# Whole-kernel program order on all five engines, per-pair x loads, first four pairs mixed from their own attention, FFN weights and PSUM split into separate tiles

A Trainium2 kernel in Tile, reviewed for correctness before it was run.

## The reference

~~~python
import numpy as np
import jax
import jax.numpy as jnp
def _softmax(x, axis=-1):
    return jax.nn.softmax(x, axis=axis)
def _gelu(x):
    return jax.nn.gelu(x, approximate=True)
def _silu(x):
    return jax.nn.silu(x)
def _sigmoid(x):
    return jax.nn.sigmoid(x)
def _layernorm(x, axis=-1, eps=1e-05):
    m = jnp.mean(x, axis=axis, keepdims=True)
    v = jnp.var(x, axis=axis, keepdims=True)
    return (x - m) / jnp.sqrt(v + eps)
def _scatter_add(tgt, idx, src, axis=0):
    return tgt.at[idx].add(src)
def _segment_sum(src, seg, n):
    return jax.ops.segment_sum(src, seg, n)
kernel_name = 'mk_adaln_ffn_d2_seqx_r4_dd6d52'
def setup_inputs(seed: int=0):
    np.random.seed(seed)
    _w = jnp.asarray
    def _rec_inputs():
        import jax
        import jax.numpy as jnp
        _rk = jax.random.key(seed)
        x = -0.000125 + 0.9999 * jax.random.normal(jax.random.fold_in(_rk, 1), (128, 64, 1024), jnp.float32)
        _lenS = 64 - jax.random.randint(jax.random.fold_in(_rk, 7), (128,), 0, max(1, 64 // 4) + 1, jnp.int32)
        _lenS2 = 64 - jax.random.randint(jax.random.fold_in(_rk, 8), (128,), 0, max(1, 64 // 4) + 1, jnp.int32)
        cond_128 = 0.0061147 + 1.02565 * jax.random.normal(jax.random.fold_in(_rk, 11), (128, 128), jnp.float32)
        fside_S_0 = -0.022604 + 0.987366 * jax.random.normal(jax.random.fold_in(_rk, 12), (64,), jnp.float32)
        return (x, cond_128, fside_S_0)
    x, cond_128, fside_S_0 = _rec_inputs()
    def _L0_cond_setup():
        import jax, jax.numpy as jnp
        import numpy as np
        K = 8
        T = 1.0
        D_EMBD = 128
        IN_C = 64
        OUT_C = 64
        BS = 32
        H = 1024
        HID = 128
        key = jax.random.key(seed)
        ks = jax.random.split(key, 10)
        s = lambda fan_in: 1.0 / np.sqrt(fan_in)
        return {'x': jax.random.normal(ks[0], (BS, IN_C, H), dtype=jnp.float32), 'embedding': jax.random.normal(ks[1], (BS, D_EMBD), dtype=jnp.float32), 'W0': jax.random.normal(ks[2], (D_EMBD, HID), dtype=jnp.float32) * s(D_EMBD), 'b0': jnp.zeros((HID,), dtype=jnp.float32), 'W1': jax.random.normal(ks[3], (HID, HID), dtype=jnp.float32) * s(HID), 'b1': jnp.zeros((HID,), dtype=jnp.float32), 'W2': jax.random.normal(ks[4], (HID, K), dtype=jnp.float32) * s(HID), 'b2': jnp.zeros((K,), dtype=jnp.float32), 'weight': jax.random.normal(ks[5], (K, OUT_C, IN_C, 1), dtype=jnp.float32) * s(IN_C), 'bias_k': jax.random.normal(ks[6], (K, OUT_C), dtype=jnp.float32) * 0.1}
    _L0_cond_all = _L0_cond_setup()
    _L0_cond_in = {k: v for k, v in _L0_cond_all.items() if k in ('W0', 'b0', 'W1', 'b1', 'W2', 'b2', 'weight', 'bias_k')}
    del _L0_cond_all
    def _L0_ffn_setup():
        import jax, jax.numpy as jnp
        import numpy as np
        D_OUT, D_IN, RANK = (1024, 1024, 128)
        BATCH, SEQ = (4, 512)
        key = jax.random.key(seed)
        kx, ka, kb, kc = jax.random.split(key, 4)
        x = jax.random.normal(kx, (BATCH, SEQ, D_IN), dtype=jnp.float32)
        A = jax.random.normal(ka, (D_OUT, RANK), dtype=jnp.float32) * (1.0 / np.sqrt(RANK))
        B = jax.random.normal(kb, (D_IN, RANK), dtype=jnp.float32) * (1.0 / np.sqrt(D_IN))
        bias = jax.random.normal(kc, (D_OUT,), dtype=jnp.float32)
        return {'x': x, 'A': A, 'B': B, 'bias': bias}
    _L0_ffn_all = _L0_ffn_setup()
    _L0_ffn_in = {k: v for k, v in _L0_ffn_all.items() if k in ('A', 'B', 'bias')}
    del _L0_ffn_all
    def _L1_cond_setup():
        import jax, jax.numpy as jnp
        import numpy as np
        from jax import lax
        N, C_IN, L = (32, 64, 1024)
        C_OUT, K, GROUPS = (64, 9, 4)
        C_DIM, PAD, STRIDE = (128, 4, 1)
        key = jax.random.key(seed)
        k1, k2, k3, k4, k5 = jax.random.split(key, 5)
        x = jax.random.normal(k1, (N, C_IN, L), dtype=jnp.float32)
        c = jax.random.normal(k2, (N, C_DIM), dtype=jnp.float32)
        weight = jax.random.normal(k3, (C_OUT, C_IN // GROUPS, K), dtype=jnp.float32)
        c_weight = jax.random.normal(k4, (C_OUT, C_DIM), dtype=jnp.float32)
        bias = jax.random.normal(k5, (C_OUT,), dtype=jnp.float32)
        return {'x': x, 'c': c, 'weight': weight, 'c_weight': c_weight, 'bias': bias}
    _L1_cond_all = _L1_cond_setup()
    _L1_cond_in = {k: v for k, v in _L1_cond_all.items() if k in ('weight', 'c_weight')}
    del _L1_cond_all
    def _L1_ffn_setup():
        import jax, jax.numpy as jnp
        import numpy as np
        NUM_EXPERTS = 4
        HIDDEN = 1024
        RANK = 8
        ALPHA = 8.0
        SCALE = ALPHA / RANK
        key = jax.random.key(seed)
        ks = jax.random.split(key, 6)
        B, T, H, E, R = (4, 1024, HIDDEN, NUM_EXPERTS, RANK)
        x = jax.random.normal(ks[0], (B, T, H), dtype=jnp.float32)
        W_up = jax.random.normal(ks[1], (H, H), dtype=jnp.float32) / np.sqrt(H)
        gate_w = jax.random.normal(ks[2], (E, H), dtype=jnp.float32) / np.sqrt(H)
        expert_bias = jnp.zeros((E,), dtype=jnp.float32)
        lora_A = jax.random.normal(ks[3], (E, R, H), dtype=jnp.float32) / np.sqrt(H)
        lora_B = jax.random.normal(ks[4], (E, H, R), dtype=jnp.float32) * 0.01
        return {'x': x, 'W_up': W_up, 'gate_w': gate_w, 'expert_bias': expert_bias, 'lora_A': lora_A, 'lora_B': lora_B}
    _L1_ffn_all = _L1_ffn_setup()
    _L1_ffn_in = {k: v for k, v in _L1_ffn_all.items() if k in ('W_up', 'gate_w', 'expert_bias', 'lora_A', 'lora_B')}
    del _L1_ffn_all
    return {'x': x, 'cond_128': cond_128, 'fside_S_0': fside_S_0, 'L0_cond_W0': _L0_cond_in['W0'], 'L0_cond_b0': _L0_cond_in['b0'], 'L0_cond_W1': _L0_cond_in['W1'], 'L0_cond_b1': _L0_cond_in['b1'], 'L0_cond_W2': _L0_cond_in['W2'], 'L0_cond_b2': _L0_cond_in['b2'], 'L0_cond_weight': _L0_cond_in['weight'], 'L0_cond_bias_k': _L0_cond_in['bias_k'], 'L0_ffn_A': _L0_ffn_in['A'], 'L0_ffn_B': _L0_ffn_in['B'], 'L0_ffn_bias': _L0_ffn_in['bias'], 'L1_cond_weight': _L1_cond_in['weight'], 'L1_cond_c_weight': _L1_cond_in['c_weight'], 'L1_ffn_W_up': _L1_ffn_in['W_up'], 'L1_ffn_gate_w': _L1_ffn_in['gate_w'], 'L1_ffn_expert_bias': _L1_ffn_in['expert_bias'], 'L1_ffn_lora_A': _L1_ffn_in['lora_A'], 'L1_ffn_lora_B': _L1_ffn_in['lora_B']}
def reference(x, cond_128, fside_S_0, L0_cond_W0, L0_cond_b0, L0_cond_W1, L0_cond_b1, L0_cond_W2, L0_cond_b2, L0_cond_weight, L0_cond_bias_k, L0_ffn_A, L0_ffn_B, L0_ffn_bias, L1_cond_weight, L1_cond_c_weight, L1_ffn_W_up, L1_ffn_gate_w, L1_ffn_expert_bias, L1_ffn_lora_A, L1_ffn_lora_B):
    import jax
    import jax.numpy as jnp
    def _L0_cond_ref(x, embedding, W0, b0, W1, b1, W2, b2, weight, bias_k):
        import jax, jax.numpy as jnp
        import numpy as np
        K = 8
        T = 1.0
        D_EMBD = 128
        IN_C = 64
        OUT_C = 64
        BS = 32
        H = 1024
        HID = 128
        h = jax.nn.gelu(embedding @ W0 + b0, approximate=False)
        h = jax.nn.gelu(h @ W1 + b1, approximate=False)
        att = jax.nn.softmax((h @ W2 + b2) / T, axis=-1)
        agg_w = jnp.einsum('bk,koi->boi', att, weight[..., 0])
        agg_b = att @ bias_k
        out = jnp.einsum('boi,bih->boh', agg_w, x) + agg_b[:, :, None]
        return out
    def _L0_ffn_ref(x, A, B, bias):
        import jax, jax.numpy as jnp
        import numpy as np
        D_OUT, D_IN, RANK = (1024, 1024, 128)
        BATCH, SEQ = (4, 512)
        weight = A @ B.T
        out = jnp.einsum('bsd,od->bso', x, weight) + bias
        return out
    def _L1_cond_ref(x, c, weight, c_weight, bias):
        import jax, jax.numpy as jnp
        import numpy as np
        from jax import lax
        N, C_IN, L = (32, 64, 1024)
        C_OUT, K, GROUPS = (64, 9, 4)
        C_DIM, PAD, STRIDE = (128, 4, 1)
        out = lax.conv_general_dilated(x, weight, window_strides=(STRIDE,), padding=[(PAD, PAD)], dimension_numbers=('NCH', 'OIH', 'NCH'), feature_group_count=GROUPS)
        ctx = jnp.einsum('nd,od->no', c, c_weight)
        out = out + ctx[:, :, None] + bias[None, :, None]
        return out
    def _L1_ffn_ref(x, W_up, gate_w, expert_bias, lora_A, lora_B):
        import jax, jax.numpy as jnp
        import numpy as np
        NUM_EXPERTS = 4
        HIDDEN = 1024
        RANK = 8
        ALPHA = 8.0
        SCALE = ALPHA / RANK
        B, T, H = x.shape
        E = gate_w.shape[0]
        x_flat = x.reshape(-1, H)
        logits = x_flat @ gate_w.T + expert_bias
        top1 = jnp.argmax(logits, axis=-1)
        one_hot = jax.nn.one_hot(top1, E, dtype=x_flat.dtype)
        base_out = jnp.einsum('bth,oh->bto', x, W_up)
        z = jnp.einsum('nh,erh->ner', x_flat, lora_A)
        d = jnp.einsum('ner,ehr->neh', z, lora_B) * SCALE
        delta = jnp.einsum('neh,ne->nh', d, one_hot)
        return base_out + delta.reshape(B, T, H)
    x = x + _L0_ffn_ref(_L0_cond_ref(x, cond_128, L0_cond_W0, L0_cond_b0, L0_cond_W1, L0_cond_b1, L0_cond_W2, L0_cond_b2, L0_cond_weight, L0_cond_bias_k), L0_ffn_A, L0_ffn_B, L0_ffn_bias)
    x = x + _L1_ffn_ref(_L1_cond_ref(x, cond_128, L1_cond_weight, L1_cond_c_weight, fside_S_0), L1_ffn_W_up, L1_ffn_gate_w, L1_ffn_expert_bias, L1_ffn_lora_A, L1_ffn_lora_B)
    return x
_drawn_inputs = setup_inputs
def setup_inputs(seed=0):
    import zlib
    import numpy as np
    out = dict(_drawn_inputs(seed))
    spreads = {'L0_cond_b0': (0.0, 0.8),
     'L0_cond_b1': (0.0, 0.55),
     'L0_cond_b2': (0.0, 0.526),
     'L1_ffn_expert_bias': (0.0, 0.8)}
    factors = {'L0_cond_bias_k': 2.669}
    for name, (base, spread) in spreads.items():
        noise = np.random.default_rng([zlib.crc32(name.encode()), seed]).standard_normal(out[name].shape)
        drawn = base * np.exp(spread * noise) if base else spread * noise
        out[name] = jnp.asarray(drawn.astype(out[name].dtype))
    for name, factor in factors.items():
        out[name] = (out[name] * factor).astype(out[name].dtype)
    return out
~~~

## The kernel before

This version passed the check below.

~~~python
from contextlib import ExitStack
import numpy as np
import concourse.bass as bass
import concourse.tile as tile
from concourse import mybir
from concourse.masks import make_identity
from concourse._compat import with_exitstack
F32 = mybir.dt.float32
AF = mybir.ActivationFunctionType
ALU = mybir.AluOpType
AX = mybir.AxisListType
PSUM = bass.MemoryType.PSUM
P = 128
NB, CH, L = 128, 64, 1024
NPAIR = NB // 2
GP = 2
NG = NPAIR // GP
NC = L // P
Q = 8
GC = 16
NGC = CH // GC
BG = 2 * NGC
PAD = 4
E, R = 4, 8
ER = E * R
GL = E + ER
COLS = ((0, 340), (340, 342), (682, 342))
NX = 3
NBD = 3
PK = tuple(np.cumsum([0, P, P, 1, 1, P, 8, 8, CH, CH, E]).tolist())
PE = mybir.EngineType.PE
@with_exitstack
def block(ctx: ExitStack, tc: tile.TileContext, a: dict, out: bass.AP):
    nc = tc.nc
    const = ctx.enter_context(tc.tile_pool(name="const", bufs=1))
    xpool = ctx.enter_context(tc.tile_pool(name="xpool", bufs=3))
    xtp = ctx.enter_context(tc.tile_pool(name="xtp", bufs=2))
    ps = ctx.enter_context(tc.tile_pool(name="ps", bufs=4, space=PSUM))
    psb = ctx.enter_context(tc.tile_pool(name="psb", bufs=1, space=PSUM))
    ps1 = ctx.enter_context(tc.tile_pool(name="ps1", bufs=1, space=PSUM))
    xbp = ctx.enter_context(tc.tile_pool(name="xbp", bufs=2))
    x1d = ctx.enter_context(tc.tile_pool(name="x1d", bufs=NX, space=bass.MemoryType.DRAM))
    bcp = ctx.enter_context(tc.tile_pool(name="bcp", bufs=3))
    z0p = ctx.enter_context(tc.tile_pool(name="z0p", bufs=2))
    cvp = ctx.enter_context(tc.tile_pool(name="cvp", bufs=1))
    ytp = ctx.enter_context(tc.tile_pool(name="ytp", bufs=2))
    sp = ctx.enter_context(tc.tile_pool(name="sp", bufs=2))
    dram = ctx.enter_context(tc.tile_pool(name="dram", bufs=1, space=bass.MemoryType.DRAM))
    def bank(name):
        return ps.tile([P, 512], F32, tag="bank", name=name)
    def loaded(name, shape, src=None, pool=const, eng=nc.sync):
        t = pool.tile(shape, F32, tag=name, name=name)
        eng.dma_start(t, a[name] if src is None else src)
        return t
    ident = const.tile([P, P], F32, name="ident")
    make_identity(nc, ident)
    xs, xts, bds, bcs = {}, {}, {}, {}
    def load_x(g, pairs=(0, GP), eng=nc.gpsimd):
        if pairs[0] == 0:
            xts[g] = xtp.tile([P, GP, NC, P], F32, tag="xt", name=f"xt{g}")
            xs[g] = xpool.tile([P, GP, L], F32, tag="x", name=f"x{g}")
        here = slice(*pairs)
        rows = slice(g * GP + pairs[0], g * GP + pairs[1])
        eng.dma_start(xts[g][:, here], a["xt"][rows].rearrange("t p c r -> p t c r"))
        eng.dma_start(xs[g][:, here], a["x"][rows].rearrange("t r l -> r t l"))
    BD = []
    for i in range(NBD):
        t = const.tile([P, GP, 2, CH], F32, name=f"bd{i}")
        nc.vector.memset(t, 0.0)
        BD.append(t)
    pk = const.tile([P, PK[-1]], F32, name="pk")
    nc.sync.dma_start(pk[:, : PK[4]], a["pk"][:, : PK[4]])
    nc.sync.dma_start(pk[:, PK[4] :], a["pk"][:, PK[4] :])
    condT, w0, b0, b1, w1, w2, b2, cwT, fs, ebias = (pk[:, f:t] for f, t in zip(PK, PK[1:]))
    warm = const.tile([P, 1], F32, name="warm")
    nc.vector.memset(warm, 0.0)
    nc.scalar.activation(warm, warm, AF.Gelu)
    bt = loaded("B", [P, NC, P])
    load_x(0, (0, 1), nc.sync)
    wk = loaded("wk", [P, 8, 2, CH], eng=nc.scalar)
    at = loaded("AT", [P, L])
    fbias = loaded("ffn_bias", [P, L], a["ffn_bias"].unsqueeze(0).partition_broadcast(P), eng=nc.scalar)
    bk = loaded("bias_k", [8, CH])
    ws = loaded("ws", [P, NGC, 2, P], eng=nc.scalar)
    wa = loaded("wa", [P, 2, 512])
    lb = loaded("lb", [3 * ER, COLS[1][1]])
    wup = const.tile([P, NC, GL + L], F32, name="wup")
    def load_wup(k):
        first, n = COLS[k]
        cols = slice(first + GL if k else 0, first + GL + n)
        nc.gpsimd.dma_start(wup[:, :, cols], a["wup"][:, :, cols])
    X = []
    for i in range(NX):
        t = cvp.tile([P, BG, P + 1], F32, tag=f"X{i}", name=f"X{i}")
        nc.gpsimd.memset(t[0 : P // 2, :, 0:1], 0.0)
        nc.gpsimd.memset(t[P // 2 : P, :, P : P + 1], 0.0)
        X.append(t)
    att = const.tile([P, 4, 32], F32, name="att")
    nc.gpsimd.memset(att, 0.0)
    ones = const.tile([P, P], F32, name="ones")
    nc.gpsimd.memset(ones, 1.0)
    rank = const.tile([P, E], F32, name="rank")
    for e in range(E):
        nc.gpsimd.memset(rank[:, e : e + 1], float(E - e))
    sel = const.tile([P, GP, CH, 2], F32, name="sel")
    nc.vector.tensor_copy(
        sel, ident[:, : 2 * GP].rearrange("p (t b) -> p t b", b=2).unsqueeze(2).to_broadcast([P, GP, CH, 2])
    )
    aggd = dram.tile([NB, CH, CH], F32, name="aggd")
    smalld = dram.tile([NB, 2, CH], F32, name="smalld")
    def load_cond(g):
        if g:
            bds[g] = BD[g % NBD]
            for b in range(2):
                nc.sync.dma_start(
                    bds[g].rearrange("(r two) t b o -> two r t b o", two=2)[b, :, :, b, :],
                    aggd.rearrange("(t two) r o -> two r t o", two=2)[b, :, g * GP : (g + 1) * GP],
                )
        bcs[g] = bcp.tile([P, GP, 2, 2, CH], F32, tag="bc", name=f"bc{g}")
        nc.sync.dma_start(
            bcs[g].rearrange("p t b k o -> p (t b k o)"),
            smalld[2 * g * GP : 2 * (g + 1) * GP]
            .rearrange("b k o -> (b k o)")
            .unsqueeze(0)
            .partition_broadcast(P),
        )
    def mlp(w, h, b, name):
        p = bank(f"p{name}")
        nc.tensor.matmul(p[:, :NB], w, h, start=True, stop=True)
        o = const.tile([P, NB], F32, tag=name, name=name)
        nc.scalar.activation(o, p[:, :NB], AF.Gelu, bias=b)
        return o
    def condition():
        h = mlp(w1, mlp(w0, condT, b0, "h0"), b1, "h1")
        p = bank("plogit")
        nc.tensor.matmul(p[:, :8], h, w2, start=True, stop=True)
        lg = const.tile([P, 8], F32, name="lg0")
        nc.vector.tensor_tensor(lg, p[:, :8], b2, ALU.add)
        nmx = const.tile([P, 1], F32, name="nmx")
        nc.vector.tensor_reduce(nmx, lg, AX.X, ALU.max, negate=True)
        ex = const.tile([P, 8], F32, name="ex")
        nc.scalar.activation(ex, lg, AF.Exp, bias=nmx)
        sm = const.tile([P, 1], F32, name="sm")
        nc.vector.tensor_reduce(sm, ex, AX.X, ALU.add)
        rs = const.tile([P, 1], F32, name="rs")
        nc.vector.reciprocal(rs, sm)
        nc.vector.tensor_scalar(att[:, :, :8], ex.unsqueeze(1).to_broadcast([P, 4, 8]), rs, None, ALU.mult)
        bred = const.tile([P, P], F32, name="bred")
        nc.vector.tensor_reduce(bred, bt.rearrange("p c k -> p k c"), AX.X, ALU.add)
        p = bank("pbsum")
        nc.tensor.matmul(p[:8, :P], ones[:, :8], bred, start=True, stop=True)
        nc.tensor.matmul(p[:, P : P + 1], bred, ones[:, :1], start=True, stop=True)
        bs8 = const.tile([8, P], F32, name="bs8")
        nc.scalar.copy(bs8, p[:8, :P])
        nc.scalar.copy(bsum, p[:, P : P + 1])
        p = bank("pattx")
        for t in range(GP):
            nc.tensor.matmul(
                p[:, t * 8 : (t + 1) * 8],
                sel[:, t].rearrange("p o b -> p (o b)"),
                att[:, 0, :8],
                start=True,
                stop=True,
            )
        attx = const.tile([P, GP, 8], F32, name="attx")
        nc.vector.tensor_copy(attx, p[:, : GP * 8].rearrange("p (t k) -> p t k", t=GP))
        p = bank("pattT")
        nc.tensor.transpose(p[:, :P], att.rearrange("p j k -> p (j k)"), ident)
        nc.scalar.copy(attT, p[:, :P])
        mv = const.tile([8, GP, 2, CH], F32, name="mv")
        nc.gpsimd.tensor_tensor(
            mv,
            attT[:8, : 2 * GP].rearrange("k (t b) -> k t b", b=2).unsqueeze(3).to_broadcast([8, GP, 2, CH]),
            bk.unsqueeze(1).unsqueeze(1).to_broadcast([8, GP, 2, CH]),
            ALU.mult,
        )
        bds[0] = const.tile([P, GP, 2, CH], F32, name="bd_first")
        for t in range(GP):
            for k in range(8):
                if k == 0:
                    nc.vector.tensor_scalar(bds[0][:, t], wk[:, k], attx[:, t, k : k + 1], None, ALU.mult)
                else:
                    nc.vector.scalar_tensor_tensor(
                        bds[0][:, t], wk[:, k], attx[:, t, k : k + 1], bds[0][:, t], ALU.mult, ALU.add
                    )
        return bs8, mv
    attT = const.tile([P, NB], F32, name="attT")
    bsum = const.tile([P, 1], F32, name="bsum")
    def condition_rest():
        p = bank("psmall")
        nc.tensor.matmul(p[:, :CH], attT[:8, :], bk, start=True, stop=True)
        nc.tensor.matmul(p[:, CH : 2 * CH], condT, cwT, start=True, stop=True)
        small = const.tile([NB, 2, CH], F32, name="small")
        nc.scalar.copy(small[:, 0], p[:, :CH])
        nc.vector.tensor_tensor(small[:, 1], p[:, CH : 2 * CH], fs, ALU.add)
        return small
    def agg_all():
        agg = const.tile([NB, 4, 2, 512], F32, name="agg")
        for h in range(2):
            ps4 = [bank(f"pagg{h}_{j}") for j in range(4)]
            for j in range(4):
                rows = slice(32 * j, 32 * (j + 1))
                nc.tensor.matmul(ps4[j], attT[rows, :], wa[rows, h], start=True, stop=True)
            for j in range(4):
                if j % 2:
                    nc.scalar.copy(agg[:, j, h], ps4[j])
                else:
                    nc.vector.tensor_copy(agg[:, j, h], ps4[j])
        return agg
    xbs, z0s, yts, opened = {}, {}, {}, {}
    def layer0_in(pr):
        x, xt = xs[pr // GP][:, pr % GP, :], xts[pr // GP]
        pxb = bank(f"pxb{pr}")
        for c in range(NC):
            nc.tensor.matmul(pxb[:, :P], xt[:, pr % GP, c, :], bt[:, c, :], start=(c == 0), stop=(c == NC - 1))
        xb = xbp.tile([P, P], F32, tag="xb", name=f"xb{pr}")
        nc.scalar.copy(xb, pxb[:, :P])
        xbs[pr] = xb
        nc.gpsimd.tensor_tensor(x, x, fbias, ALU.add)
    def layer0_mix(pr, first=None):
        g, t = pr // GP, pr % GP
        pz = bank(f"pz{pr}")
        nc.tensor.matmul(
            pz[:, :P], xbs.pop(pr), bds[g][:, t].rearrange("p b o -> p (b o)"), start=True, stop=not first
        )
        z0 = z0p.tile([P, P], F32, tag="z0", name=f"z0_{pr}")
        to = z0.rearrange("k (o b) -> k b o", b=2)
        pzv = pz[:, :P].rearrange("k (b o) -> k b o", b=2)
        if first:
            bs8, mv = first
            nc.tensor.matmul(pz[:, :P], bs8, mv[:, t].rearrange("k b o -> k (b o)"), start=False, stop=True)
            nc.scalar.copy(to, pzv)
        else:
            nc.vector.scalar_tensor_tensor(to, bcs[g][:, t, :, 0, :], bsum, pzv, ALU.mult, ALU.add)
        z0s[pr] = z0
    def layer0_out(pr, cond=None):
        x, z0 = xs[pr // GP][:, pr % GP, :], z0s.pop(pr)
        xt = X[pr % NX]
        d = x1d.tile([Q, P, P], F32, tag="x1d", name=f"x1d{pr}")
        dv = d.rearrange("q (c g) m -> (q c) g m", g=BG)
        h = P // 2
        for hf in range(2):
            cols = slice(hf * 512, (hf + 1) * 512)
            qs = slice(hf * Q // 2, (hf + 1) * Q // 2)
            pd = bank(f"pd{pr}_{hf}")
            nc.tensor.matmul(pd, z0, at[:, cols], start=True, stop=True)
            nc.vector.tensor_tensor(x[:, cols], pd, x[:, cols], ALU.add)
            nc.sync.dma_start(
                d[qs].rearrange("q r m -> r q m"), x[:, cols].rearrange("r (q m) -> r q m", m=P)
            )
        if cond is not None:
            nc.sync.dma_start(smalld, cond)
        nc.sync.dma_start(xt[h:, :, :P], dv[:h])
        nc.sync.dma_start(xt[:h, :, 1 : P + 1], dv[h:])
    def conv(pr, batches=(0, 1)):
        xt = X[pr % NX]
        if 0 in batches:
            yts[pr] = ytp.tile([P, Q, P], F32, tag="yt", name=f"yt{pr}")
        yt = yts[pr]
        for b in batches:
            pc = bank(f"pc{pr}_{b}")
            for g in range(NGC):
                for s in range(2):
                    nc.tensor.matmul(
                        pc[:, g * P : (g + 1) * P],
                        xt[:, 2 * g + b, s : s + P],
                        ws[:, g, s, :],
                        start=(s == 0),
                        stop=(s == 1),
                    )
            nc.vector.tensor_tensor(
                yt.rearrange("m q (o g two) -> m two g q o", two=2, g=NGC)[:, b],
                pc.rearrange("m (g q o) -> m g q o", g=NGC, q=Q),
                bcs[pr // GP][:, pr % GP, b, 1, :]
                .rearrange("m (g o) -> m g o", g=NGC)
                .unsqueeze(2)
                .to_broadcast([P, NGC, Q, GC]),
                ALU.add,
            )
    def ffn_in(pr):
        yt = yts.pop(pr)
        pb = psb.tile([P, 3, 512], F32, tag="base", name=f"pb{pr}")
        opened[pr] = pb, ffn_bank(pr, pb, 0, yt)
        ffn_bank(pr, pb, 1, yt)
        ffn_turn(pr)
        ffn_bank(pr, pb, 2, yt)
    def ffn_bank(pr, pb, k, yt):
        x = xs[pr // GP][:, pr % GP, :]
        first, n = COLS[k]
        of = 0 if k == 0 else GL
        for c in range(NC):
            nc.tensor.matmul(
                pb[:, k, : GL - of + n],
                yt[:, c, :],
                wup[:, c, of + first : GL + first + n],
                start=(c == 0),
                stop=(c == NC - 1 and k == 0),
            )
        if k:
            return
        lg = sp.tile([P, E], F32, tag="lg", name=f"lg{pr}")
        nc.vector.tensor_tensor(lg, pb[:, 0, :E], ebias, ALU.add)
        mx = sp.tile([P, 1], F32, tag="mx", name=f"mx{pr}")
        nc.vector.tensor_reduce(mx, lg, AX.X, ALU.max)
        sc = sp.tile([P, E], F32, tag="sc", name=f"sc{pr}")
        nc.vector.scalar_tensor_tensor(sc, lg, mx, rank, ALU.is_equal, ALU.mult)
        ms = sp.tile([P, 1], F32, tag="ms", name=f"ms{pr}")
        nc.vector.tensor_reduce(ms, sc, AX.X, ALU.max)
        oh = sp.tile([P, E], F32, tag="oh", name=f"oh{pr}")
        nc.vector.tensor_scalar(oh, sc, ms, None, ALU.is_equal)
        zm = sp.tile([P, 3, E, R], F32, tag="zm", name=f"zm{pr}")
        for k in range(3):
            nc.vector.tensor_tensor(
                zm[:, k],
                pb[:, 0, E:GL].rearrange("p (e r) -> p e r", e=E),
                oh.unsqueeze(2).to_broadcast([P, E, R]),
                ALU.mult,
            )
        n = COLS[0][1]
        nc.vector.tensor_tensor(x[:, :n], pb[:, 0, GL:GL + n], x[:, :n], ALU.add)
        return zm
    def ffn_turn(pr):
        pb, zm = opened[pr]
        pzt = ps1.tile([3 * ER, P], F32, tag="zt", name=f"pzt{pr}")
        nc.tensor.transpose(pzt, zm.rearrange("p k e r -> p (k e r)"), ident)
        zt = sp.tile([3 * ER, P], F32, tag="zts", name=f"zt{pr}")
        nc.scalar.copy(zt, pzt)
        opened[pr] = pb, zt
    def ffn_out(pr):
        x = xs[pr // GP][:, pr % GP, :]
        pb, zt = opened.pop(pr)
        pl = bank(f"pl{pr}")
        for k, (first, n) in enumerate(COLS):
            rows = slice(k * ER, (k + 1) * ER)
            to = pb[:, k, :n] if k else pl[:, :n]
            nc.tensor.matmul(to, zt[rows, :], lb[rows, :n], start=(k == 0), stop=True)
        n = COLS[0][1]
        nc.vector.tensor_tensor(x[:, :n], pl[:, :n], x[:, :n], ALU.add)
        xv = x[:, n:].rearrange("p (k c) -> p k c", k=2)
        nc.vector.tensor_tensor(xv, pb[:, 1:, : COLS[1][1]], xv, ALU.add)
        nc.sync.dma_start(out[pr], x)
    with tc.manual_schedule(engines={PE, mybir.EngineType.Pool, mybir.EngineType.SP}):
        first = condition()
        layer0_in(0)
        load_wup(0)
        load_x(0, (1, 2))
        load_wup(1)
        load_wup(2)
        load_x(1)
        layer0_mix(0, first)
        small = condition_rest()
        layer0_out(0, small)
        load_cond(0)
        agg = agg_all()
        layer0_in(1)
        layer0_mix(1, first)
        layer0_out(1)
        conv(0)
        nc.sync.dma_start(aggd.rearrange("b i o -> b (i o)"), agg.rearrange("b j h n -> b (j h n)"))
        load_cond(1)
        for pr in range(NPAIR):
            g = pr // GP
            ahead, more = pr + 2, pr + 1 < NPAIR
            if pr % GP == 0 and g + 2 < NG:
                load_x(g + 2)
                load_cond(g + 2)
            ffn_in(pr)
            ffn_out(pr)
            if ahead < NPAIR:
                layer0_in(ahead)
            if more:
                conv(pr + 1, (0,))
            if ahead < NPAIR:
                layer0_mix(ahead)
            if more:
                conv(pr + 1, (1,))
            if ahead < NPAIR:
                layer0_out(ahead)
            if pr % GP == GP - 1:
                del xs[g], xts[g], bds[g], bcs[g]
def _by_rows(v):
    v = v.reshape(2, NGC, GC, *v.shape[2:])
    return np.moveaxis(v, (2, 1, 0), (0, 1, 2)).reshape(P, *v.shape[3:])
def _by_channel(w, axis):
    return np.take(w, np.arange(CH).reshape(NGC, GC).T.ravel(), axis)
def _phased(w):
    return w.reshape(*w.shape[:-1], P, Q).swapaxes(-1, -2).reshape(w.shape)
def _rows(w):
    n = w.shape[0]
    return _phased(w).T.reshape(Q, P, n).transpose(1, 0, 2)
def _banks(w):
    n = COLS[1][1]
    return np.concatenate([np.pad(w[:, f : f + k], ((0, 0), (0, n - k))) for f, k in COLS])
def _taps(w):
    ws = np.zeros((Q, GC, NGC, 2, Q, GC), w.dtype)
    for g in range(NGC):
        own = w[g * GC : (g + 1) * GC]
        for s in range(2):
            for p in range(Q):
                for q in range(Q):
                    k = Q * s + p - q
                    if 0 <= k < w.shape[2]:
                        ws[p, :, g, s, q, :] = own[:, :, k].T
    return ws.reshape(P, NGC, 2, P)
def kernel(**inputs):
    import concourse.bacc as bacc
    from concourse.bass_utils import run_bass_kernel_spmd
    i = {k: np.asarray(v) for k, v in inputs.items()}
    x = _phased(np.stack([_by_rows(i["x"][2 * t : 2 * t + 2]) for t in range(NPAIR)]))
    w = _by_channel(_by_channel(i["L0_cond_weight"][..., 0], 1), 2).transpose(2, 0, 1)[..., None]
    lora_a = i["L1_ffn_lora_A"].reshape(ER, L)
    arrays = {
        "x": x,
        "xt": x.reshape(NPAIR, P, NC, P).transpose(0, 3, 2, 1),
        "pk": np.concatenate(
            [
                i["cond_128"].T,
                i["L0_cond_W0"],
                i["L0_cond_b0"][:, None],
                i["L0_cond_b1"][:, None],
                i["L0_cond_W1"],
                i["L0_cond_W2"],
                np.tile(i["L0_cond_b2"], (P, 1)),
                i["L1_cond_c_weight"].T,
                np.tile(i["fside_S_0"], (P, 1)),
                np.tile(i["L1_ffn_expert_bias"], (P, 1)),
            ],
            1,
        ),
        "wk": np.stack(
            [np.pad(w, ((0, 0),) * 3 + ((b, 1 - b),)) for b in range(2)], 1
        ).reshape(P, 8, CH, 2).swapaxes(2, 3),
        "wa": np.pad(
            w[..., 0].swapaxes(0, 1).reshape(8, 4, 1024).swapaxes(0, 1), ((0, 0), (0, 24), (0, 0))
        ).reshape(P, 2, 512),
        "bias_k": _by_channel(i["L0_cond_bias_k"], 1),
        "AT": _phased(i["L0_ffn_A"].T),
        "B": _rows(i["L0_ffn_B"].T),
        "ffn_bias": _phased(i["L0_ffn_bias"]),
        "ws": _taps(i["L1_cond_weight"]),
        "wup": np.concatenate(
            [_rows(np.concatenate([i["L1_ffn_gate_w"], lora_a])), _phased(_rows(i["L1_ffn_W_up"]))], -1
        ),
        "lb": _banks(_phased(i["L1_ffn_lora_B"].transpose(0, 2, 1).reshape(ER, L))),
    }
    arrays = {k: np.ascontiguousarray(v) for k, v in arrays.items()}
    nc = bacc.Bacc("TRN2", target_bir_lowering=False, num_devices=1)
    aps = {
        k: nc.dram_tensor(f"in_{k}", v.shape, mybir.dt.from_np(v.dtype), kind="ExternalInput").ap()
        for k, v in arrays.items()
    }
    out = nc.dram_tensor("out", (NPAIR, P, L), F32, kind="ExternalOutput").ap()
    with tile.TileContext(nc) as tc:
        block(tc, aps, out)
    r = run_bass_kernel_spmd(nc, [{f"in_{k}": v for k, v in arrays.items()}], core_ids=[0])
    got = r.results[0]["out"].reshape(NPAIR, GC, NGC, 2, Q, P)
    return np.ascontiguousarray(got.transpose(0, 3, 2, 1, 5, 4)).reshape(NB, CH, L)
~~~

## The change

The change shortens the start-up of the two-layer kernel and fixes the instruction order on every engine instead of only PE, Pool and SP. Inputs are loaded one pair at a time, four pairs ahead. The first `FIRST = 4` pairs build their mixing matrix and bias term directly from the attention rows, so the full aggregation and its DRAM round trip can move to trip 1. The up-projection weights become three tiles, and its first PSUM bank becomes a tile of its own, so the routing work on that bank is separate from the other two.

~~~diff
--- before.py
+++ after.py
@@ -26,16 +26,16 @@
 GL = E + ER
 COLS = ((0, 340), (340, 342), (682, 342))
 NX = 3
 NBD = 3
+FIRST = 4
 PK = tuple(np.cumsum([0, P, P, 1, 1, P, 8, 8, CH, CH, E]).tolist())
-PE = mybir.EngineType.PE
 @with_exitstack
 def block(ctx: ExitStack, tc: tile.TileContext, a: dict, out: bass.AP):
     nc = tc.nc
     const = ctx.enter_context(tc.tile_pool(name="const", bufs=1))
-    xpool = ctx.enter_context(tc.tile_pool(name="xpool", bufs=3))
-    xtp = ctx.enter_context(tc.tile_pool(name="xtp", bufs=2))
+    xpool = ctx.enter_context(tc.tile_pool(name="xpool", bufs=7))
+    xtp = ctx.enter_context(tc.tile_pool(name="xtp", bufs=4))
     ps = ctx.enter_context(tc.tile_pool(name="ps", bufs=4, space=PSUM))
     psb = ctx.enter_context(tc.tile_pool(name="psb", bufs=1, space=PSUM))
     ps1 = ctx.enter_context(tc.tile_pool(name="ps1", bufs=1, space=PSUM))
     xbp = ctx.enter_context(tc.tile_pool(name="xbp", bufs=2))
@@ -45,8 +45,10 @@
     cvp = ctx.enter_context(tc.tile_pool(name="cvp", bufs=1))
     ytp = ctx.enter_context(tc.tile_pool(name="ytp", bufs=2))
     sp = ctx.enter_context(tc.tile_pool(name="sp", bufs=2))
     dram = ctx.enter_context(tc.tile_pool(name="dram", bufs=1, space=bass.MemoryType.DRAM))
+    ET = mybir.EngineType
+    ctx.enter_context(tc.manual_schedule(engines={ET.PE, ET.Pool, ET.SP, ET.Activation, ET.DVE}))
     def bank(name):
         return ps.tile([P, 512], F32, tag="bank", name=name)
     def loaded(name, shape, src=None, pool=const, eng=nc.sync):
         t = pool.tile(shape, F32, tag=name, name=name)
@@ -54,16 +56,13 @@
         return t
     ident = const.tile([P, P], F32, name="ident")
     make_identity(nc, ident)
     xs, xts, bds, bcs = {}, {}, {}, {}
-    def load_x(g, pairs=(0, GP), eng=nc.gpsimd):
-        if pairs[0] == 0:
-            xts[g] = xtp.tile([P, GP, NC, P], F32, tag="xt", name=f"xt{g}")
-            xs[g] = xpool.tile([P, GP, L], F32, tag="x", name=f"x{g}")
-        here = slice(*pairs)
-        rows = slice(g * GP + pairs[0], g * GP + pairs[1])
-        eng.dma_start(xts[g][:, here], a["xt"][rows].rearrange("t p c r -> p t c r"))
-        eng.dma_start(xs[g][:, here], a["x"][rows].rearrange("t r l -> r t l"))
+    def load_x(pr, eng=nc.gpsimd):
+        xts[pr] = xtp.tile([P, NC, P], F32, tag="xt", name=f"xt{pr}")
+        xs[pr] = xpool.tile([P, L], F32, tag="x", name=f"x{pr}")
+        eng.dma_start(xts[pr], a["xt"][pr])
+        eng.dma_start(xs[pr], a["x"][pr])
     BD = []
     for i in range(NBD):
         t = const.tile([P, GP, 2, CH], F32, name=f"bd{i}")
         nc.vector.memset(t, 0.0)
@@ -74,22 +73,20 @@
     condT, w0, b0, b1, w1, w2, b2, cwT, fs, ebias = (pk[:, f:t] for f, t in zip(PK, PK[1:]))
     warm = const.tile([P, 1], F32, name="warm")
     nc.vector.memset(warm, 0.0)
     nc.scalar.activation(warm, warm, AF.Gelu)
+    bk = loaded("bias_k", [8, CH])
     bt = loaded("B", [P, NC, P])
-    load_x(0, (0, 1), nc.sync)
+    load_x(0, nc.sync)
+    at = loaded("AT", [P, L])
     wk = loaded("wk", [P, 8, 2, CH], eng=nc.scalar)
-    at = loaded("AT", [P, L])
     fbias = loaded("ffn_bias", [P, L], a["ffn_bias"].unsqueeze(0).partition_broadcast(P), eng=nc.scalar)
-    bk = loaded("bias_k", [8, CH])
-    ws = loaded("ws", [P, NGC, 2, P], eng=nc.scalar)
-    wa = loaded("wa", [P, 2, 512])
-    lb = loaded("lb", [3 * ER, COLS[1][1]])
-    wup = const.tile([P, NC, GL + L], F32, name="wup")
-    def load_wup(k):
+    wups = []
+    def load_wup(k, eng):
         first, n = COLS[k]
         cols = slice(first + GL if k else 0, first + GL + n)
-        nc.gpsimd.dma_start(wup[:, :, cols], a["wup"][:, :, cols])
+        wups.append(const.tile([P, NC, cols.stop - cols.start], F32, name=f"wup{k}"))
+        eng.dma_start(wups[k], a["wup"][:, :, cols])
     X = []
     for i in range(NX):
         t = cvp.tile([P, BG, P + 1], F32, tag=f"X{i}", name=f"X{i}")
         nc.gpsimd.memset(t[0 : P // 2, :, 0:1], 0.0)
@@ -101,16 +98,17 @@
     nc.gpsimd.memset(ones, 1.0)
     rank = const.tile([P, E], F32, name="rank")
     for e in range(E):
         nc.gpsimd.memset(rank[:, e : e + 1], float(E - e))
-    sel = const.tile([P, GP, CH, 2], F32, name="sel")
+    sel = const.tile([P, FIRST, CH, 2], F32, name="sel")
     nc.vector.tensor_copy(
-        sel, ident[:, : 2 * GP].rearrange("p (t b) -> p t b", b=2).unsqueeze(2).to_broadcast([P, GP, CH, 2])
+        sel,
+        ident[:, : 2 * FIRST].rearrange("p (t b) -> p t b", b=2).unsqueeze(2).to_broadcast([P, FIRST, CH, 2]),
     )
     aggd = dram.tile([NB, CH, CH], F32, name="aggd")
     smalld = dram.tile([NB, 2, CH], F32, name="smalld")
     def load_cond(g):
-        if g:
+        if g * GP >= FIRST:
             bds[g] = BD[g % NBD]
             for b in range(2):
                 nc.sync.dma_start(
                     bds[g].rearrange("(r two) t b o -> two r t b o", two=2)[b, :, :, b, :],
@@ -144,47 +142,38 @@
         nc.vector.tensor_reduce(sm, ex, AX.X, ALU.add)
         rs = const.tile([P, 1], F32, name="rs")
         nc.vector.reciprocal(rs, sm)
         nc.vector.tensor_scalar(att[:, :, :8], ex.unsqueeze(1).to_broadcast([P, 4, 8]), rs, None, ALU.mult)
-        bred = const.tile([P, P], F32, name="bred")
-        nc.vector.tensor_reduce(bred, bt.rearrange("p c k -> p k c"), AX.X, ALU.add)
+    def turn_att():
+        p = bank("pattT")
+        nc.tensor.transpose(p[:, :P], att.rearrange("p j k -> p (j k)"), ident)
+        nc.scalar.copy(attT, p[:, :P])
+    bred = const.tile([P, P], F32, name="bred")
+    def b_sums():
         p = bank("pbsum")
         nc.tensor.matmul(p[:8, :P], ones[:, :8], bred, start=True, stop=True)
         nc.tensor.matmul(p[:, P : P + 1], bred, ones[:, :1], start=True, stop=True)
-        bs8 = const.tile([8, P], F32, name="bs8")
         nc.scalar.copy(bs8, p[:8, :P])
         nc.scalar.copy(bsum, p[:, P : P + 1])
-        p = bank("pattx")
-        for t in range(GP):
-            nc.tensor.matmul(
-                p[:, t * 8 : (t + 1) * 8],
-                sel[:, t].rearrange("p o b -> p (o b)"),
-                att[:, 0, :8],
-                start=True,
-                stop=True,
-            )
-        attx = const.tile([P, GP, 8], F32, name="attx")
-        nc.vector.tensor_copy(attx, p[:, : GP * 8].rearrange("p (t k) -> p t k", t=GP))
-        p = bank("pattT")
-        nc.tensor.transpose(p[:, :P], att.rearrange("p j k -> p (j k)"), ident)
-        nc.scalar.copy(attT, p[:, :P])
-        mv = const.tile([8, GP, 2, CH], F32, name="mv")
-        nc.gpsimd.tensor_tensor(
-            mv,
-            attT[:8, : 2 * GP].rearrange("k (t b) -> k t b", b=2).unsqueeze(3).to_broadcast([8, GP, 2, CH]),
-            bk.unsqueeze(1).unsqueeze(1).to_broadcast([8, GP, 2, CH]),
-            ALU.mult,
-        )
-        bds[0] = const.tile([P, GP, 2, CH], F32, name="bd_first")
-        for t in range(GP):
-            for k in range(8):
-                if k == 0:
-                    nc.vector.tensor_scalar(bds[0][:, t], wk[:, k], attx[:, t, k : k + 1], None, ALU.mult)
-                else:
-                    nc.vector.scalar_tensor_tensor(
-                        bds[0][:, t], wk[:, k], attx[:, t, k : k + 1], bds[0][:, t], ALU.mult, ALU.add
-                    )
-        return bs8, mv
+    attx, bdx, mv = {}, {}, {}
+    def own_att(pr):
+        p = bank(f"pattx{pr}")
+        nc.tensor.matmul(p[:, :8], sel[:, pr].rearrange("p o b -> p (o b)"), att[:, 0, :8], start=True, stop=True)
+        attx[pr] = const.tile([P, 8], F32, name=f"attx{pr}")
+        nc.vector.tensor_copy(attx[pr], p[:, :8])
+    def own_bias(pr):
+        mv[pr] = const.tile([8, 2, CH], F32, name=f"mv{pr}")
+        for b in range(2):
+            nc.scalar.activation(mv[pr][:, b], bk, AF.Copy, scale=attT[:8, 2 * pr + b : 2 * pr + b + 1])
+    def own_bd(pr):
+        bdx[pr] = const.tile([P, 2, CH], F32, name=f"bdx{pr}")
+        for k in range(8):
+            w = attx[pr][:, k : k + 1]
+            if k == 0:
+                nc.vector.tensor_scalar(bdx[pr], wk[:, k], w, None, ALU.mult)
+            else:
+                nc.vector.scalar_tensor_tensor(bdx[pr], wk[:, k], w, bdx[pr], ALU.mult, ALU.add)
+    bs8 = const.tile([8, P], F32, name="bs8")
     attT = const.tile([P, NB], F32, name="attT")
     bsum = const.tile([P, 1], F32, name="bsum")
     def condition_rest():
         p = bank("psmall")
@@ -205,37 +194,35 @@
                 if j % 2:
                     nc.scalar.copy(agg[:, j, h], ps4[j])
                 else:
                     nc.vector.tensor_copy(agg[:, j, h], ps4[j])
-        return agg
+        nc.sync.dma_start(aggd.rearrange("b i o -> b (i o)"), agg.rearrange("b j h n -> b (j h n)"))
     xbs, z0s, yts, opened = {}, {}, {}, {}
     def layer0_in(pr):
-        x, xt = xs[pr // GP][:, pr % GP, :], xts[pr // GP]
+        xt = xts.pop(pr)
         pxb = bank(f"pxb{pr}")
         for c in range(NC):
-            nc.tensor.matmul(pxb[:, :P], xt[:, pr % GP, c, :], bt[:, c, :], start=(c == 0), stop=(c == NC - 1))
+            nc.tensor.matmul(pxb[:, :P], xt[:, c, :], bt[:, c, :], start=(c == 0), stop=(c == NC - 1))
         xb = xbp.tile([P, P], F32, tag="xb", name=f"xb{pr}")
         nc.scalar.copy(xb, pxb[:, :P])
         xbs[pr] = xb
-        nc.gpsimd.tensor_tensor(x, x, fbias, ALU.add)
-    def layer0_mix(pr, first=None):
+    def layer0_mix(pr):
         g, t = pr // GP, pr % GP
+        own = pr < FIRST
         pz = bank(f"pz{pr}")
-        nc.tensor.matmul(
-            pz[:, :P], xbs.pop(pr), bds[g][:, t].rearrange("p b o -> p (b o)"), start=True, stop=not first
-        )
+        bd = bdx[pr] if own else bds[g][:, t]
+        nc.tensor.matmul(pz[:, :P], xbs.pop(pr), bd.rearrange("p b o -> p (b o)"), start=True, stop=not own)
         z0 = z0p.tile([P, P], F32, tag="z0", name=f"z0_{pr}")
         to = z0.rearrange("k (o b) -> k b o", b=2)
         pzv = pz[:, :P].rearrange("k (b o) -> k b o", b=2)
-        if first:
-            bs8, mv = first
-            nc.tensor.matmul(pz[:, :P], bs8, mv[:, t].rearrange("k b o -> k (b o)"), start=False, stop=True)
+        if own:
+            nc.tensor.matmul(pz[:, :P], bs8, mv[pr].rearrange("k b o -> k (b o)"), start=False, stop=True)
             nc.scalar.copy(to, pzv)
         else:
             nc.vector.scalar_tensor_tensor(to, bcs[g][:, t, :, 0, :], bsum, pzv, ALU.mult, ALU.add)
         z0s[pr] = z0
     def layer0_out(pr, cond=None):
-        x, z0 = xs[pr // GP][:, pr % GP, :], z0s.pop(pr)
+        x, z0 = xs[pr], z0s.pop(pr)
         xt = X[pr % NX]
         d = x1d.tile([Q, P, P], F32, tag="x1d", name=f"x1d{pr}")
         dv = d.rearrange("q (c g) m -> (q c) g m", g=BG)
         h = P // 2
@@ -276,31 +263,26 @@
                 .unsqueeze(2)
                 .to_broadcast([P, NGC, Q, GC]),
                 ALU.add,
             )
-    def ffn_in(pr):
-        yt = yts.pop(pr)
-        pb = psb.tile([P, 3, 512], F32, tag="base", name=f"pb{pr}")
-        opened[pr] = pb, ffn_bank(pr, pb, 0, yt)
-        ffn_bank(pr, pb, 1, yt)
-        ffn_turn(pr)
-        ffn_bank(pr, pb, 2, yt)
-    def ffn_bank(pr, pb, k, yt):
-        x = xs[pr // GP][:, pr % GP, :]
+    def ffn_bank(pr, k):
+        x, yt = xs[pr], yts[pr]
         first, n = COLS[k]
-        of = 0 if k == 0 else GL
+        of = GL if k == 0 else 0
+        if k == 0:
+            opened[pr] = [
+                psb.tile([P, 512], F32, tag="base0", name=f"pb0_{pr}"),
+                psb.tile([P, 2, 512], F32, tag="base", name=f"pb{pr}"),
+            ]
+        pb = opened[pr][0] if k == 0 else opened[pr][1][:, k - 1]
         for c in range(NC):
             nc.tensor.matmul(
-                pb[:, k, : GL - of + n],
-                yt[:, c, :],
-                wup[:, c, of + first : GL + first + n],
-                start=(c == 0),
-                stop=(c == NC - 1 and k == 0),
+                pb[:, : of + n], yt[:, c, :], wups[k][:, c], start=(c == 0), stop=(c == NC - 1 and k == 0)
             )
         if k:
             return
         lg = sp.tile([P, E], F32, tag="lg", name=f"lg{pr}")
-        nc.vector.tensor_tensor(lg, pb[:, 0, :E], ebias, ALU.add)
+        nc.vector.tensor_tensor(lg, pb[:, :E], ebias, ALU.add)
         mx = sp.tile([P, 1], F32, tag="mx", name=f"mx{pr}")
         nc.vector.tensor_reduce(mx, lg, AX.X, ALU.max)
         sc = sp.tile([P, E], F32, tag="sc", name=f"sc{pr}")
         nc.vector.scalar_tensor_tensor(sc, lg, mx, rank, ALU.is_equal, ALU.mult)
@@ -308,77 +290,98 @@
         nc.vector.tensor_reduce(ms, sc, AX.X, ALU.max)
         oh = sp.tile([P, E], F32, tag="oh", name=f"oh{pr}")
         nc.vector.tensor_scalar(oh, sc, ms, None, ALU.is_equal)
         zm = sp.tile([P, 3, E, R], F32, tag="zm", name=f"zm{pr}")
-        for k in range(3):
+        for j in range(3):
             nc.vector.tensor_tensor(
-                zm[:, k],
-                pb[:, 0, E:GL].rearrange("p (e r) -> p e r", e=E),
+                zm[:, j],
+                pb[:, E:GL].rearrange("p (e r) -> p e r", e=E),
                 oh.unsqueeze(2).to_broadcast([P, E, R]),
                 ALU.mult,
             )
-        n = COLS[0][1]
-        nc.vector.tensor_tensor(x[:, :n], pb[:, 0, GL:GL + n], x[:, :n], ALU.add)
-        return zm
+        nc.vector.tensor_tensor(x[:, :n], pb[:, GL : GL + n], x[:, :n], ALU.add)
+        opened[pr].append(zm)
     def ffn_turn(pr):
-        pb, zm = opened[pr]
+        zm = opened[pr].pop()
         pzt = ps1.tile([3 * ER, P], F32, tag="zt", name=f"pzt{pr}")
         nc.tensor.transpose(pzt, zm.rearrange("p k e r -> p (k e r)"), ident)
         zt = sp.tile([3 * ER, P], F32, tag="zts", name=f"zt{pr}")
         nc.scalar.copy(zt, pzt)
-        opened[pr] = pb, zt
+        opened[pr].append(zt)
     def ffn_out(pr):
-        x = xs[pr // GP][:, pr % GP, :]
-        pb, zt = opened.pop(pr)
+        x = xs.pop(pr)
+        _, pb, zt = opened.pop(pr)
+        del yts[pr]
         pl = bank(f"pl{pr}")
         for k, (first, n) in enumerate(COLS):
             rows = slice(k * ER, (k + 1) * ER)
-            to = pb[:, k, :n] if k else pl[:, :n]
+            to = pb[:, k - 1, :n] if k else pl[:, :n]
             nc.tensor.matmul(to, zt[rows, :], lb[rows, :n], start=(k == 0), stop=True)
         n = COLS[0][1]
         nc.vector.tensor_tensor(x[:, :n], pl[:, :n], x[:, :n], ALU.add)
         xv = x[:, n:].rearrange("p (k c) -> p k c", k=2)
-        nc.vector.tensor_tensor(xv, pb[:, 1:, : COLS[1][1]], xv, ALU.add)
+        nc.vector.tensor_tensor(xv, pb[:, :, : COLS[1][1]], xv, ALU.add)
         nc.sync.dma_start(out[pr], x)
-    with tc.manual_schedule(engines={PE, mybir.EngineType.Pool, mybir.EngineType.SP}):
-        first = condition()
-        layer0_in(0)
-        load_wup(0)
-        load_x(0, (1, 2))
-        load_wup(1)
-        load_wup(2)
-        load_x(1)
-        layer0_mix(0, first)
-        small = condition_rest()
-        layer0_out(0, small)
-        load_cond(0)
-        agg = agg_all()
-        layer0_in(1)
-        layer0_mix(1, first)
-        layer0_out(1)
-        conv(0)
-        nc.sync.dma_start(aggd.rearrange("b i o -> b (i o)"), agg.rearrange("b j h n -> b (j h n)"))
-        load_cond(1)
-        for pr in range(NPAIR):
-            g = pr // GP
-            ahead, more = pr + 2, pr + 1 < NPAIR
-            if pr % GP == 0 and g + 2 < NG:
-                load_x(g + 2)
-                load_cond(g + 2)
-            ffn_in(pr)
-            ffn_out(pr)
-            if ahead < NPAIR:
-                layer0_in(ahead)
-            if more:
-                conv(pr + 1, (0,))
-            if ahead < NPAIR:
-                layer0_mix(ahead)
-            if more:
-                conv(pr + 1, (1,))
-            if ahead < NPAIR:
-                layer0_out(ahead)
-            if pr % GP == GP - 1:
-                del xs[g], xts[g], bds[g], bcs[g]
+    def add_fbias(pr, eng):
+        eng.tensor_tensor(xs[pr], xs[pr], fbias, ALU.add)
+    condition()
+    nc.vector.tensor_reduce(bred, bt.rearrange("p c k -> p k c"), AX.X, ALU.add)
+    ws = loaded("ws", [P, NGC, 2, P], eng=nc.scalar)
+    own_att(0)
+    turn_att()
+    own_bias(0)
+    layer0_in(0)
+    b_sums()
+    own_bd(0)
+    add_fbias(0, nc.vector)
+    layer0_mix(0)
+    load_wup(0, nc.scalar)
+    small = condition_rest()
+    layer0_out(0, small)
+    load_cond(0)
+    load_wup(1, nc.sync)
+    load_x(1, nc.sync)
+    load_wup(2, nc.sync)
+    lb = loaded("lb", [3 * ER, COLS[1][1]])
+    for pr in range(1, FIRST):
+        own_att(pr)
+        own_bias(pr)
+        own_bd(pr)
+    add_fbias(1, nc.gpsimd)
+    load_x(2)
+    load_x(3)
+    wa = loaded("wa", [P, 2, 512], eng=nc.gpsimd)
+    conv(0)
+    for pr in range(NPAIR):
+        ahead, more = pr + 2, pr + 1 < NPAIR
+        if pr + 4 < NPAIR:
+            load_x(pr + 4)
+        if pr % GP == 0 and pr + GP < NPAIR and pr:
+            load_cond(pr // GP + 1)
+        if ahead < NPAIR:
+            add_fbias(ahead, nc.gpsimd)
+        ffn_bank(pr, 0)
+        if pr == 0:
+            layer0_in(1)
+            layer0_mix(1)
+            layer0_out(1)
+            load_cond(1)
+        ffn_bank(pr, 1)
+        ffn_turn(pr)
+        ffn_bank(pr, 2)
+        ffn_out(pr)
+        if pr == 1:
+            agg_all()
+        if ahead < NPAIR:
+            layer0_in(ahead)
+        if more:
+            conv(pr + 1, (0,))
+        if ahead < NPAIR:
+            layer0_mix(ahead)
+        if more:
+            conv(pr + 1, (1,))
+        if ahead < NPAIR:
+            layer0_out(ahead)
 def _by_rows(v):
     v = v.reshape(2, NGC, GC, *v.shape[2:])
     return np.moveaxis(v, (2, 1, 0), (0, 1, 2)).reshape(P, *v.shape[3:])
 def _by_channel(w, axis):
~~~

## The check

The check is the build for the chip, then a run in the instruction-level simulator with its race detector on. The run must end, and the outputs must be finite and agree with the reference within bounds. The ways it can end:

A. it passes
B. a data race: two accesses to the same memory (SBUF, PSUM or DRAM) that nothing orders, a PSUM bank conflict among them
C. a semaphore race: a wait that different increments can meet, or an increment or clear that is not ordered with a wait and can change what the wait sees
D. deadlock or hang: instructions wait on each other for ever, whether the build finds the cycle, the simulator stops, or the run times out
E. NaN or inf turns up in an output or on the way
F. wrong values: finite, but they differ from the reference by more than the check allows
G. a read of memory that was never written or still holds another tile's data, or an access out of bounds
H. the build refuses the kernel: no space, an operand or instruction that the hardware rules do not allow, or a check of the builder such as low-precision accumulation
I. the chip stops the program with an error

## The review, before the run

**Program order and slots (highest risk).** All five engines now follow the code's order. A deadlock therefore needs an instruction whose slot, or whose input, depends on something later in the code.

- `xtp`, 4 slots: trip `pr` loads `xt[pr+4]` into the slot of `xt[pr]`. That tile's last read is `layer0_in(pr)`, in trip `pr-2`, in trip 0 for pair 1, or before the loop for pair 0. At trip 0 the tiles xt1 to xt4 fill the four slots, and xt0 was read before the loop. Safe.
- `xpool`, 7 slots: pairs `pr..pr+4` are live, which is five. The slot needed belongs to `x[pr-3]`, whose output DMA was issued in trip `pr-3`. Safe.
- `bcp`, 3 slots: group 0 loads before the loop, group 1 in trip 0, and group `pr//2+1` at even `pr` from 2 to 60, so groups 0 to 31 all load. Group 3 (trip 4) takes group 0's slot, last read by `conv(1)` in trip 0. The removed `del` of `bcs` leaves only Python references; the release depends on the accessors.
- `bank`, 4 slots: each function finishes with its bank before the next function starts. `agg_all` takes four at once after `ffn_out(1)`, with none open. Safe.
- `yt`, `xb`, `z0`, `zm` and `zts` are each consumed before a third tile is written.

**PSUM.** The count is 4 (`bank`) + 1 (`base0`) + 2 (`base`) + 1 (`zt`) = 8 banks, exactly full. In banks 1 and 2 the open group is closed by `start=(k == 0), stop=True` in `ffn_out`, into `pb[:, k - 1, :n]`, which matches `opened[pr][1][:, k - 1]`. Other starts between them fall in other banks. The Trainium skill's PSUM page says a starting matmul clears bits only in its own bank and quadrants, so these sums survive.

**SBUF.** Const is about 93 KB (`agg` 16 KB, `wup` tiles 34 KB). x is 28.7 KB, xt 16.4 KB, X 12.4 KB, yt 8.2 KB and the rest about 11 KB. The total is near 170 KB per partition, and the skill's SBUF page gives about 208 KB usable.

**Indices.**
- `wups` widths are 376, 342 and 342. They are appended in the order 0, 1, 2, so `wups[k]` is right. `pb[:, : of + n]` has the same widths.
- `sel[:, pr]` selects batch `2*pr+b` for row `(o b)`. `attT[:8, 2 * pr + b : ...]` is the same batch with k on partitions.
- The sum over k of `bs8` times `mv` gives the bias term, as before.
- `bds[g]` is read only when `pr >= FIRST`, and `load_cond` fills it from g = 2, in trip 2. `aggd` is written in trip 1.
- `add_fbias` runs once per pair: 0 and 1 before the loop, 2 to 63 as `ahead`.
- `opened[pr]` holds base0, base, zm, then zt in place of zm. The unpacking in `ffn_out` agrees.
- `ws`, `lb` and `wa` are closure names, each bound before its first call.

**Uninitialised reads.** The border columns of X, the zeros of `att` and the off-diagonal zeros of `BD` are all still set. Pairs 0 to 3 use `bdx`, whose zeros come from the padded `wk`.

**DRAM.** `smalld`, `aggd` and `x1d` are tracked tiles, and each write stands before its reads in the code. X[(pr+2)%3] was last read by `conv(pr-1)` in trip `pr-2`.

**Operands.** `nc.scalar.activation(mv[pr][:, b], bk, AF.Copy, scale=attT[...])` is the new instruction form. The skill's ScalarE page allows a per-partition pointer as scale. The shapes are [8, 64] with an [8, 1] scale, all on partition 0.

**Numerics.** Pairs 2 and 3 now sum the aggregation on DVE in fp32, as pairs 0 and 1 already did. A flipped argmax needs a near tie at about 1e-6.

The place that deserves the least trust is the five-engine program order together with exactly full `xtp` and PSUM. Each slot chain closes backwards in the code.

A 83%, B 3%, C 1%, D 6%, E 1%, F 2%, G 1%, H 3%, I 0%.

Forecast: A

## The result

The version passed the check. It also gave the right result on a Trainium2 chip.

## Why

The run shows that the kernel builds, ends without a race and agrees with the reference. The reasons below come from the code. None of the slips described was run.

**Slots under a fixed order.** Every engine now follows the code, so a wait must point at something that can still happen. One ring to check runs through Pool. In trip `pr`, `load_x(pr + 4)` stands before `add_fbias(ahead, nc.gpsimd)` on the same queue, and `layer0_out(ahead)` at the end of that trip needs that addition.

`bufs=7` for `xpool` gives `x[pr+4]` the slot of `x[pr-3]`, whose output store stands in trip `pr-3`. The load therefore waits only for earlier work.

Suppose the old `bufs=3` had been kept for the new one-pair tiles. In code order, trip 0 has `load_x(4)`, then `add_fbias(2)`, then `layer0_out(2)`, and trip 1 has `ffn_out(1)`. The load would wait for `x1`, which `ffn_out(1)` frees. The VectorE work of `ffn_out(1)` stands behind `layer0_out(2)`, which waits for `add_fbias(2)`, and that stands behind the load on Pool. That is a closed ring. With four slots the load would wait only for `ffn_out(0)`, which comes before `layer0_out(2)`.

**Order of the aggregation.** `agg_all()` moved to trip 1 and now stores `aggd` itself. The first reader is `load_cond(2)` in trip 2, under `if g * GP >= FIRST`. Pairs 0 to 3 take `bdx[pr]`, and the test `own = pr < FIRST` agrees with that guard because `FIRST` is a multiple of `GP`. With `FIRST = 3`, the guard would be false for group 1, so `bds[1]` would never be set, and pair 3, no longer one of its own, would fail on the lookup `bds[g]` while the kernel is built.

**The bias of the first four pairs.** `own_bias` scales `bk` by `attT[:8, 2 * pr + b : 2 * pr + b + 1]`. Rows 0 to 7 of `attT` are the eight attention weights and the column is the batch. The product with `bs8` closes the sum in `pz` with `start=False, stop=True`. The other path uses `bsum` and `bcs` instead, so the bias enters once on each path.

**The split PSUM and weight tiles.** Banks count 4 + 1 + 2 + 1 = 8. The widths of `wups` are 36 + 340 = 376, 342 and 342, and `pb[:, : of + n]` gives the same. Banks 1 and 2 stay open until `ffn_out` adds the low-rank part with `start=(k == 0)`, which is false for them. The index became `k - 1` in both places, `opened[pr][1][:, k - 1]` and `pb[:, k - 1, :n]`. Leaving `pb[:, k, :n]` would have put bank 1's part into bank 2 and reached past the tile for k = 2.

**The moved bias addition.** `add_fbias` left `layer0_in` and is now called by hand: pairs 0 and 1 before the loop, pairs 2 to 63 as `ahead`. Each call stands before the `layer0_out` that adds into the same `x`. A missed or doubled pair would have given wrong values without an error.

**Numerics.** Pairs 2 and 3 now sum their mixing matrix in eight VectorE steps in place of the matmul. The routing compares for exact equality, but with its own maximum, so rounding can change the chosen expert only at near ties between experts.

**What is not settled.** The pass does not show how many slots each pool needs or how near any token came to a routing tie. It also says nothing of speed, since no time is given.

## On a chip

A simulator pass leaves open whether the chip's rounding in matmuls and activations keeps the same expert at `sc, lg, mx, rank, ALU.is_equal`. The stated chip result shows that the output was right for these inputs; it does not show the choice made for each token. This rests on the code and that result.

## The review in hindsight

The forecast was right. The deciding step was to trace each slot back to its last reader under the new fixed order: "The slot needed belongs to `x[pr-3]`, whose output DMA was issued in trip `pr-3`." The counts of PSUM banks, the widths of `wups` and the once-per-pair check of `add_fbias` closed other places.

One weakness lies in where it put its least trust. It rightly named the five-engine program order, but "together with exactly full `xtp` and PSUM". By the code, two or three `xtp` slots would mainly delay Pool: with two, `load_x(pr + 4)` would wait for `layer0_in(pr + 2)` in the same trip, which needs nothing queued behind it on Pool. With its old count of three, `xpool` would have closed a ring, because `add_fbias` sits behind the load and `layer0_out` needs it. The review gave safe slot numbers there but did not follow that ring.

## What to carry to other kernels

When a change fixes the order on more engines, list for each prefetch what stands behind it on its own queue, and check that freeing its slot needs none of that work. When tiles shrink from a group to one item, count the buffers again in the new unit, because the old number covers less. When work moves out of a helper and is called by hand, count that every item gets it exactly once and before its first reader.
